# A change to a kernel

A Trainium2 kernel in raw Bass. Each change is traced through the code before it is run; then its result is given, and at the end why.

## The inputs

The reference program's inputs, by name, type and shape:

~~~text
L0_attn_in_features: float32 [32, 256, 128]
L0_attn_Wq: float32 [128, 128]
L0_attn_Wk: float32 [128, 128]
L0_attn_Wv: float32 [128, 128]
L0_attn_Wo: float32 [128, 128]
L0_ffn_integration_weight: float32 [128]
L0_ffn_mu: float32 [128]
L0_ffn_router_w1: float32 [128, 32]
L0_ffn_router_b1: float32 [32]
L0_ffn_router_w2: float32 [32, 8]
L0_ffn_router_b2: float32 [8]
L0_ffn_halt_w1: float32 [128, 32]
L0_ffn_halt_b1: float32 [32]
L0_ffn_halt_w2: float32 [32, 1]
L0_ffn_halt_b2: float32 [1]
L0_ffn_expert_w1: float32 [8, 256, 64]
L0_ffn_expert_b1: float32 [8, 64]
L0_ffn_expert_w2: float32 [8, 64, 384]
L0_ffn_expert_b2: float32 [8, 384]
L0_ffn_shared_w1: float32 [256, 64]
L0_ffn_shared_b1: float32 [64]
L0_ffn_shared_w2: float32 [64, 384]
L0_ffn_shared_b2: float32 [384]
L0_ffn_shared_weight: float32 []
L0_ffn_refine_w1: float32 [128, 256]
L0_ffn_refine_b1: float32 [256]
L0_ffn_refine_w2: float32 [256, 128]
L0_ffn_refine_b2: float32 [128]
L1_attn_time_maa_x: float32 [1, 1, 128]
L1_attn_time_maa_rg: float32 [1, 1, 128]
L1_attn_time_maa_wa: float32 [1, 1, 128]
L1_attn_time_maa_k: float32 [1, 1, 128]
L1_attn_time_maa_v: float32 [1, 1, 128]
L1_attn_time_maa_w1: float32 [128, 128]
L1_attn_time_maa_w2: float32 [4, 32, 128]
L1_attn_time_decay: float32 [1, 1, 128]
L1_attn_time_decay_w1: float32 [128, 64]
L1_attn_time_decay_w2: float32 [64, 128]
L1_attn_time_faaaa: float32 [1, 1, 2, 64]
L1_attn_time_aaaaa: float32 [1, 1, 128]
L1_attn_time_aaa_w1: float32 [128, 16]
L1_attn_time_aaa_w2: float32 [16, 128]
L1_attn_time_kkk_w1: float32 [128, 16]
L1_attn_time_kkk_w2: float32 [16, 128]
L1_attn_gate_w1: float32 [128, 128]
L1_attn_gate_w2: float32 [128, 128]
L1_attn_ma_w1: float32 [128, 16]
L1_attn_ma_w2: float32 [16, 128]
L1_attn_time_misc_a: float32 [1, 1, 128]
L1_attn_mk_w1: float32 [128, 16]
L1_attn_mk_w2: float32 [16, 128]
L1_attn_time_misc_k: float32 [1, 1, 128]
L1_attn_w_receptance: float32 [128, 128]
L1_attn_w_key: float32 [128, 128]
L1_attn_w_value: float32 [128, 128]
L1_attn_w_output: float32 [128, 128]
L1_attn_ln_w: float32 [128]
L1_attn_ln_b: float32 [128]
L1_ffn_conf_w: float32 [8, 128]
L1_ffn_conf_b: float32 [8]
L1_ffn_gate_w: float32 [8, 512, 128]
L1_ffn_up_w: float32 [8, 512, 128]
L1_ffn_down_w: float32 [8, 128, 512]
L1_ffn_wealth: float32 [8]
~~~

## The kernel

This version passes the check below. Parts that the changes do not touch are left out, as marked.

~~~python
from contextlib import ExitStack
from itertools import islice
import numpy as np
import concourse.bass as bass
from concourse import mybir
F32 = mybir.dt.float32
F32R = mybir.dt.float32r
BF16 = mybir.dt.bfloat16
U32 = mybir.dt.uint32
ALU = mybir.AluOpType
ACT = mybir.ActivationFunctionType
AX = mybir.AxisListType
# ... lines 13 to 27 left out
        self.e, self.at = e, {}
    def wait_ge(self, signal=None, *event):
        if signal is not None and not isinstance(self.e, Counting):
            n = signal.count[event]
            if n > self.at.get(signal.sem.name, 0):
                self.e.wait_ge(signal.sem, n)
                self.at[signal.sem.name] = n
class Counting:
    def then_inc(self, *a):
        return self
# ... lines 38 to 46 left out
        self.ids, self.n, self.at, self.before, self.given = list(ids), 0, {}, {}, {}
        self.held = {}
    def take(self, *use):
        i = self.ids[self.n % len(self.ids)]
        self.n += 1
        self.at[use], self.before[use] = i, self.held.get(i)
        self.held[i] = use
        return i
    def give(self, use, signal, *event):
        self.given[use] = (signal, *event)
    def free(self, *use):
        old = self.before[use]
        return self.given.get(old, ()) if old is not None else ()
# ... lines 60 to 65 left out
        self.ps = ctx.enter_context(nc.psum_tensor("ps", [128, 8, 512], F32))[:, :, :]
# ... lines 67 to 91 left out
        out, at = {}, 0
# ... lines 93 to 137 left out
def stage_a(c):
    ps, xT = c.ps, c.xT
# ... lines 140 to 160 left out
    zero = c.new_signal("a_zero")
# ... lines 162 to 167 left out
    misc = c.banks([4, 5])
# ... lines 169 to 180 left out
    def pool(pool):
        pool.e.memset(va, 0.0).then_inc(*zero("va"))
        pool.e.memset(nm, 0.0).then_inc(*zero("nm"))
# ... lines 184 to 297 left out
    def act(act):
# ... lines 299 to 306 left out
        def prep(u, s):
# ... lines 308 to 337 left out
            elif s == 11:
                k = misc.at.get(("wv", u), 0)
                act.wait_ge(feat, u, "wv")
                act.wait_ge(zero, "va")
# ... lines 342 to 361 left out
    def dve(dve):
# ... lines 363 to 414 left out
        def nm_split(b, h):
# ... lines 416 to 424 left out
            dve.wait_ge(zero, "nm")
# ... lines 426 to 465 left out
    p.update(wq=by_head(x["L0_attn_Wq"].T), wk=by_head(x["L0_attn_Wk"].T), wv=x["L0_attn_Wv"].T, wo=wo,
             ones=np.tile(np.kron(np.eye(4, dtype=np.float32), np.ones((1, 8), np.float32)).reshape(1, 128), (128, 1)))
    return stack(p, LAYOUT["A"])
PAIRS, SUBS, MACROS, ROW_B = 28, 92, 23, 131
# ... lines 470 to 480 left out
def top_two(dve, done, sc, desc, r, tmp, wide=(128, 64, 8)):
# ... lines 482 to 484 left out
    dbc = desc.rearrange("p (a e) -> p a e", a=1).broadcast_to(wide)
    def one(i, src, mx, oh):
        at = tmp[:, :, 2 + 4 * i:3 + 4 * i]
        dve.e.tensor_reduce(mx, src, AX.X, ALU.max).then_inc(*done(i, "max"))
        dve.wait_ge(done, i, "max")
        dve.e.tensor_tensor(cand, src, mx.broadcast_to(wide), ALU.is_equal).then_inc(*done(i, "eq"))
# ... lines 491 to 495 left out
        dve.e.tensor_tensor(oh, cand, at.broadcast_to(wide), ALU.is_equal).then_inc(*done(i, "hot"))
# ... lines 497 to 504 left out
def two_weights(dve, done, exped, r, tmp, event=("exp",)):
# ... lines 506 to 513 left out
        self.c, self.w, self.xc, self.sq, self.misc, self.out = c, w, xc, sq, misc, out
# ... lines 515 to 571 left out
def stage_b(c):
    ps, xT = c.ps, c.xT
# ... lines 574 to 585 left out
    hr = sb1([128, 2, 512])
# ... lines 587 to 600 left out
    x0, x1, v1, x2 = sb([128, 3, 512]), sb([128, 2, 512]), sb([128, 2, 512]), sb([128, 3, 512])
# ... lines 602 to 604 left out
    GP, L, G, U = sb([128, 2, 3, 512]), sb([128, 3, 512]), sb([128, 3, 512]), sb([128, 3, 512])
# ... lines 606 to 613 left out
    misc = c.banks([6, 7])
# ... lines 615 to 636 left out
    pairs = c.aps["wP"]
# ... lines 638 to 644 left out
    def sp(sp):
        sp.wait_ge(c.ended, "A")
        sp.wait_ge(tabled, "table")
        def weights(i):
# ... lines 649 to 651 left out
            for s in range(4):
                n = 4 * i + s
                own = sp.e.value_load(table[0:1, 1, n:n + 1], min_val=0, max_val=(PAIRS - 1) * 128)
                sp.e.dma_start(pw[:, i % HELD, s, :], pairs[bass.ds(own, 128), :]).then_inc(
# ... lines 656 to 659 left out
        for i in range(MACROS):
# ... lines 661 to 673 left out
            sp.e.dma_start(part, empty[:, 0:lot * ROW].rearrange("p (a k) -> p a k", a=1).broadcast_to(list(part.shape))
# ... lines 675 to 686 left out
    def pe(pe):
# ... lines 688 to 702 left out
        def score(bt):
# ... lines 704 to 708 left out
            for j in range(4):
                m = pe.e.matmul(own[:, :, j, :], hr[:, z, sub(j)], w["rw2"], start=False, stop=True,
# ... lines 711 to 734 left out
        def bring(i, _):
# ... lines 736 to 741 left out
            for n in range(2):
                k = misc.take("cb", i, n)
                pe.wait_ge(*misc.free("cb", i, n))
                for s in range(4):
                    m = pe.e.matmul(ps[:, k, sub(s)], xin[:, i % X_DEEP, s, 129 + n:130 + n].broadcast_to([128, 128]),
                                    w["ident"], start=(s == 0), stop=True, skip_group_check=True)
                m.then_inc(*cb_pe(i, n))
        def hidden(i, it):
            xi, wi = tile(x0, i) if it == 0 else x1[:, i % 2, :], pw[:, i % HELD, :, :]
# ... lines 751 to 826 left out
    def act(act):
# ... lines 828 to 837 left out
        def feel(bt):
# ... lines 839 to 842 left out
            act.e.activation(hr[:, bt % 2, :], ps[:, hidden_r.at.get((bt,), 0), :], ACT.Gelu,
# ... lines 844 to 882 left out
        def centre(i, it):
# ... lines 884 to 891 left out
            act.e.activation(xm[:, it, :], x1[:, i % 2, :] if it else tile(x0, i), ACT.Identity,
# ... lines 893 to 895 left out
        def soft(i, it):
            k, to = trio.at.get(("three", i, it, 1), 0), L if it else GP[:, 1, :, :]
# ... lines 898 to 927 left out
    def dve(dve):
# ... lines 929 to 934 left out
        dve.e.tensor_tensor(rf2.rearrange("p (m n) -> p m n", m=2), w["rf2"].rearrange("p (m n) -> p m n", m=2),
                            w["iw"].rearrange("p (m n) -> p m n", m=1).broadcast_to([128, 2, 128]), ALU.mult)
# ... lines 937 to 945 left out
        def choose(bt):
# ... lines 947 to 957 left out
            for e in range(7):
                m = dve.e.tensor_tensor(many[:, at:at + 7 - e, :], sel[:, e + 1:8, :],
                                        sel[:, e:e + 1, :].broadcast_to([128, 7 - e, 16]), ALU.mult)
# ... lines 961 to 968 left out
            if bt:
                dve.wait_ge(ranked, bt, "own")
                dve.e.tensor_tensor(prior, prior, run.rearrange("p (g j) -> p g j", j=1).broadcast_to([128, PAIRS, 16]),
# ... lines 972 to 976 left out
        def place(bt):
# ... lines 978 to 981 left out
            dve.e.tensor_tensor(upto, ps[:, k, 0:448].rearrange("p (g j) -> p g j", j=16),
                                w["base"].rearrange("p (g j) -> p g j", j=1).broadcast_to([128, PAIRS, 16]),
# ... lines 984 to 1027 left out
        by_sub = lambda v, n: v.rearrange("p (i a) -> p i a", a=1).broadcast_to([128, SUBS, n])
        by_key = lambda v, n: v.rearrange("p (a g) -> p a g", a=1).broadcast_to([128, SUBS, n])
        six, begun = (past[:, 0, :, 0:6], past[:, 0, :, 8:14]), tb[:, 5, :]
# ... lines 1031 to 1037 left out
        dve.e.tensor_reduce(begun, past[:, 1, :, :], AX.X, ALU.add).then_inc(*tabled("begun"))
        dve.wait_ge(tabled, "begun")
        dve.e.scalar_tensor_tensor(out=begun, in0=begun, scalar=-128.0, in1=w["count128"], op0=ALU.mult,
                                   op1=ALU.add).then_inc(*tabled("within"))
        dve.wait_ge(tabled, "within")
        dve.e.scalar_tensor_tensor(out=begun, in0=owner, scalar=float(AREA), in1=begun, op0=ALU.mult,
# ... lines 1044 to 1064 left out
        dve.e.tensor_copy(table[:, 0, :], begun)
        dve.e.tensor_copy(table[:, 1, :], tb[:, 4, :]).then_inc(*tabled("table"))
        dve.wait_ge(scattered)
        def bring(i, _):
# ... lines 1069 to 1073 left out
            dve.e.tensor_copy(tile(x0, i), ps[:, k, :]).then_inc(*x_dve(i))
# ... lines 1075 to 1081 left out
        def soft(i, it):
            k, to = trio.at.get(("three", i, it, 1), 0), L if it else GP[:, 1, :, :]
# ... lines 1084 to 1088 left out
            if it:
                dve.wait_ge(halt, i, it, "xm")
                dve.e.tensor_tensor(L, L, xm[:, 1:2, :].broadcast_to(one3), ALU.mult).then_inc(*upd(i, 1, "xm"))
# ... lines 1092 to 1094 left out
        def gates(i, it):
            if it == 0:
# ... lines 1097 to 1113 left out
                dve.e.tensor_tensor(GP[:, :, 0, :], GP[:, :, 0, :],
                                    hx.rearrange("p (a n) -> p a n", a=1).broadcast_to(two),
# ... lines 1116 to 1120 left out
                dve.e.scalar_tensor_tensor(out=x1[:, i % 2, :], in0=GP[:, 0, 0, :], scalar=-0.025, in1=tile(x0, i),
# ... lines 1122 to 1125 left out
            vb = vh.rearrange("p (a n) -> p a n", a=1).broadcast_to(one3)
# ... lines 1127 to 1132 left out
            dve.e.tensor_tensor(L, U, L, ALU.subtract).then_inc(*upd(i, 1, "next"))
            dve.wait_ge(upd, i, 1, "next")
            dve.e.tensor_tensor(L[:, 1:3, :], L[:, 1:3, :], cb[:, i % 3, :, :], ALU.mult).then_inc(*upd(i, 1, "c"))
            dve.wait_ge(gate, i, 1, 2)
            dve.wait_ge(upd, i, 1, "c")
            dve.e.scalar_tensor_tensor(out=G, in0=G, scalar=1.0, in1=L, op0=ALU.add,
# ... lines 1139 to 1174 left out
    def pool(pool):
        pool.wait_ge(c.ended, "A")
        pool.e.memset(empty, 0.0).then_inc(*blank("zero"))
        pool.wait_ge(blank, "zero")
# ... lines 1179 to 1190 left out
        pool.e.memset(hs[96:128, :, :], 0.0).then_inc(*ones("zero"))
        pool.wait_ge(ones, "zero")
        pool.e.memset(hs[96:97, :, :], 1.0).then_inc(*ones("h"))
        pool.wait_ge(ones, "h")
        def bring(i, _):
            if i >= 3:
                pool.wait_ge(three_s, i - 3, 1, 2)
            pool.e.tensor_copy(hots[:, i % 3, :].rearrange("p (s n) -> p s n", n=128),
                               hot[:, 4 * i:4 * i + 4].rearrange("p (s n) -> p s n", n=1)
                               .broadcast_to([128, 4, 128])).then_inc(*x_pool(i, "hot"))
# ... lines 1201 to 1203 left out
            pool.e.tensor_tensor(own, own, fixed.rearrange("p (s n) -> p s n", s=1).broadcast_to([128, 4, 128]),
# ... lines 1205 to 1217 left out
def pack_b(x):
# ... lines 1219 to 1225 left out
    p.update(rw1=np.concatenate([np.concatenate([z(128, 32 * q), f("router_w1"), z(128, 96 - 32 * q)], 1)
                                  for q in range(4)], 1), rb1=col(np.tile(f("router_b1"), 4)), rw2=np.concatenate([np.concatenate([z(32, 8 * q), f("router_w2"), z(32, 24 - 8 * q)], 1) for q in range(4)], 0),
             rb2=np.concatenate([np.tile(f("router_b2"), 16)[None], z(127, 128)], 0), desc=rows(np.arange(8, 0, -1)))
# ... lines 1229 to 1236 left out
    p["hw2"] = np.concatenate([z(64, 128), np.broadcast_to(f("halt_w2"), (32, 128)), z(32, 128)], 0)
    p["hb2"] = np.broadcast_to(f("halt_b2"), (128, 1))
    p["sw"] = np.broadcast_to(f("shared_weight"), (128, 1))
# ... lines 1240 to 1252 left out
    f = lambda n: x["L0_ffn_" + n]
    w1, b1, w2 = f("expert_w1"), f("expert_b1"), f("expert_w2")
    out = []
    for a in range(8):
        for b in range(a + 1, 8):
            out.append(np.concatenate([w1[a][0:128], w1[b][0:128], w1[a][128:256], w1[b][128:256],
                                       np.concatenate([w2[a], w2[b]], 0),
                                       np.concatenate([b1[a], b1[b]]).reshape(128, 1)], 1))
    return np.ascontiguousarray(np.concatenate(out, 0))
LAYOUT["C"] = [("mean", 128, 128), ("ident", 128, 128), ("eps", 128, 1), ("one", 128, 1), ("bones", 128, 128), ("bmean", 128, 128),
               ("masks", 128, 5 * 32), ("imask", 128, 32), ("reset", 128, 512),
               ("mw1", 128, 128), ("mw2", 128, 512), ("maa", 128, 5), ("td", 128, 1), ("fa", 128, 1),
               ("ab", 128, 3), ("wr", 128, 128), ("wk", 128, 128), ("wv", 128, 128), ("wo", 128, 128),
               ("gw1", 128, 128), ("gw2", 128, 128), ("waw1", 128, 128), ("kw1", 128, 128),
               ("waw2", 128, 384), ("kw2", 128, 256), ("lnw", 128, 1), ("lnb", 128, 1), ("gneps", 128, 1),
               ("k10ln2", 128, 1),
               ("cw", 128, 8), ("cbias", 128, 32), ("ones", 128, 128), ("wealth", 128, 8), ("desc", 128, 8),
# ... lines 1270 to 1278 stand in the diff
             "L": [(u, half) for u in range(16) for half in range(2)][1:],
             "S": [(u,) for u in range(16)]}
    at = {name: 0 for name in lanes}
    pace = {name: 0.0 for name in lanes}
    begun = {k: 0 for k in range(-4, 64)}
    done = {("E", 0), ("L", 0, 0)}
    def ready(name):
        if not lanes[name]:
            return False
        u = lanes[name][0][0]
        if name == "E":
# ... lines 1290 to 1296 stand in the diff
        at[name] += 1
        if name == "S" and at[name] == WRITTEN:
            done.add(("x", *lanes[name][0]))
        if at[name] == STEPS[name]:
            done.add((name, *lanes[name].pop(0)))
            at[name] = 0
        return step
    for n in range(STEPS["E"]):
        yield "E", 0, n
    for n in range(STEPS["L"]):
        yield "L", 0, 0, n
    active, k = [], 0
    while k < 64 or active:
        if k < 64 and (not active or (len(active) == 1 and begun[active[0]] >= HALFWAY)):
            while ("L", k // 4, k % 4 // 2) not in done:
                for name in ("L", "E", "S"):
                    if ready(name):
# ... lines 1314 to 1317 left out
        for a in list(active):
            yield "I", a, begun[a]
            begun[a] += 1
            if begun[a] == STEPS["I"]:
                active.remove(a)
            for name in lanes:
                pace[name] = min(pace[name] + PACE[name], 1.0 + PACE[name])
# ... lines 1325 to 1327 left out
    while lanes["S"]:
        yield advance("S")
def by(v, n):
    return v.rearrange("p (b n) -> p b n", n=n)
def stage_c(c):
    ps, xT = c.ps, c.xT
# ... lines 1334 to 1344 left out
    G = sb([128, 3, 16])
    Sx = sb([128, 3, 2, 64])
    LB = sb([128, 4, 2, 512])
    AR = sb([128, 5, 4, 2, 64])
    aR, rT = sb([128, 512]), sb([128, 2, 512])
    aT, bH, kH = (sb([128, 512]) for _ in range(3))
    MT = sb([128, 2, 2, 4, 32])
    TM = sb([128, 2, 4, 128])
    R = sb([128, 2, 2, 128])
    X1, AV, TT = sb([128, 2, 2, 32]), sb([128, 2, 2, 64]), sb([128, 2, 2, 32])
    Z = sb([128, 2, 2, 2, 3, 32])
# ... lines 1356 to 1365 left out
    tb = by(spare[:, 16 * TILES:19 * TILES], TILES)
    te = by(spare[:, 19 * TILES:19 * TILES + 16], 8)
    heads = (slice(0, 64), slice(64, 128))
    pairs, misc = c.banks([0, 2]), c.banks([4, 5, 6, 7])
    zero, hb_s = c.new_signal("c_zero"), c.new_signal("c_half_bias")
    e_pe, e_act, e_dve, e_pool = (c.new_signal(f"c_feat_{n}") for n in ("pe", "act", "dve", "pool"))
    l_act, l_dve, l_pool = (c.new_signal(f"c_level_{n}") for n in ("act", "dve", "pool"))
    i_pe, i_act, i_dve = (c.new_signal(f"c_chunk_{n}") for n in ("pe", "act", "dve"))
# ... lines 1374 to 1377 left out
    def levels_free(e, u, half):
        if u:
            e.wait_ge(i_pe, 4 * (u - 1) + 2 * half + 1, "tp")
    def levels_ready(e, u, half):
        e.wait_ge(e_dve, u, "G")
        e.wait_ge(l_act, u, half, "end")
        e.wait_ge(l_dve, u, half, "end")
        e.wait_ge(l_pool, u, half, "kh")
        e.wait_ge(l_pool, u, half, "e2", 3)
# ... lines 1387 to 1399 left out
    def pe(pe):
        pe.wait_ge(c.ended, "B")
        pe.wait_ge(c.loaded_c)
        def hold(k, n):
            pe.e.matmul(ps[:, k, 0:n], w["bones"], w["reset"][:, 0:n], start=True, stop=True, skip_group_check=True)
# ... lines 1405 to 1408 left out
        def feat(u, s):
# ... lines 1410 to 1435 left out
            elif s == 13:
                pe.wait_ge(e_act, u, "9a")
                pe.wait_ge(e_act, u, "9b")
                pe.wait_ge(zero, "c")
                one(u, "kk", w["kw2"][:, 0:128], P[9])
                one(u, "s0", w["waw2"][:, 128:256], P[8])
                one(u, "s1", w["waw2"][:, 256:384], P[8])
                one(u, "s2", w["kw2"][:, 128:256], P[9])
            elif s == 14:
                one(u, "dw", w["waw2"][:, 0:128], P[8])
            elif s == 19:
                pe.wait_ge(e_act, u, "kk2")
                one(u, "n", w["bones"], P[3])
        def chunk(k, s):
            u, tile, y = k // 4, k % 4, k % 2
            z, cols = u % 3, slice(k % 4 * 128, k % 4 * 128 + 128)
            mtv, quads = MT[:, y, :, :, :], [slice(32 * i, 32 * i + 32) for i in range(4)]
# ... lines 1453 to 1463 stand in the diff
                            ts = slice(tile * 128 + 32 * i, tile * 128 + 32 * i + 32)
                            for h, hr in enumerate(heads):
# ... lines 1466 to 1488 stand in the diff
                for h, q in own:
                    m = pe.e.matmul(ps[q, b, h * 64 + 32:h * 64 + 64], mtv[q, h, 0, :], X1[q, y, h, :], start=False,
                                    stop=True, skip_group_check=True)
                m.then_inc(*i_pe(k, "z", 1))
                b = misc.take("av", k)
                pe.wait_ge(i_act, k, "tm")
                pe.wait_ge(*misc.free("av", k))
                for h, q in own:
# ... lines 1497 to 1509 stand in the diff
                    pe.e.matmul(new[q, h, lo:2, :], old[q, h, 2, :], old[q, h, lo:2, :], start=(h == 0), stop=False,
                                skip_group_check=True)
                for h, q in own:
                    pe.e.matmul(new[q, h, 2, :], old[q, h, 0, :], old[q, h, 2, :], start=False, stop=True,
                                skip_group_check=True)
                for h, q in own:
# ... lines 1516 to 1525 stand in the diff
                for h, q in own:
# ... lines 1527 to 1537 stand in the diff
                for h, q in own:
# ... lines 1539 to 1545 stand in the diff
                pe.wait_ge(*pairs.free("bd", k, 1))
                hold(b, 256)
                pe.wait_ge(i_act, k, "ap")
                pe.wait_ge(i_dve, k, "lev", 5)
                block = [(ch, h, quads[ch]) for ch in range(4) for h in range(2)]
                for ch, h, tr in block:
                    pe.e.matmul(ps[heads[h], ch, 0:64], R[tr, y, h, 0:64], TM[tr, y, 2, heads[h]], start=True,
                                stop=True, skip_group_check=True)
                for ch, h, tr in block:
                    pe.e.matmul(ps[heads[h], ch, 128:160], R[tr, y, h, 0:64], mtv[tr, h, 1, :], start=False, stop=True,
                                skip_group_check=True)
                for ch, h, tr in block:
                    pe.e.matmul(ps[heads[h], ch, 64:128], TM[tr, y, 2, heads[h]], R[tr, y, h, 64:128],
                                start=False, stop=False, skip_group_check=True)
                for ch, h, tr in block:
                    pe.e.matmul(ps[heads[h], ch, 64:128], TM[tr, y, 3, heads[h]], TM[tr, y, 1, heads[h]],
                                start=False, stop=True, skip_group_check=True)
                for ch, h, tr in block:
                    pe.e.matmul(ps[heads[h], ch, 160:192], TM[tr, y, 1, heads[h]], mtv[tr, h, 3, :], start=False,
                                stop=False, skip_group_check=True)
                for ch, h, tr in block:
                    m = pe.e.matmul(ps[heads[h], ch, 160:192], R[tr, y, h, 64:128], mtv[tr, h, 1, :], start=False,
                                    stop=True, skip_group_check=True)
                m.then_inc(*i_pe(k, "bd"))
        def state(u, s):
            z, s = u % 2, s - 1
            if 0 <= s <= 6:
                ck = s + 1
                cur = Sx[:, s % 3, :, :]
                if ck < 7:
                    k = misc.take("s", u, ck)
                    pe.wait_ge(*misc.free("s", u, ck))
                    hold(k, 256)
                pe.wait_ge(s_dve, u, "S", s)
                if ck < 7:
                    pe.wait_ge(i_act, 4 * u + 3, "bd")
                    for b in range(2):
                        for hr in heads:
                            m = pe.e.matmul(ps[hr, k, b * 64:b * 64 + 64], BN[hr, z, ck, b, 0:64], cur[hr, b, :],
# ... lines 1585 to 1596 left out
            elif s == 8:
                k = misc.take("fc", u)
                pe.wait_ge(*misc.free("fc", u))
                hold(k, 256)
# ... lines 1601 to 1628 left out
            elif s == 18:
                k = misc.take("rl", u)
                pe.wait_ge(*misc.free("rl", u))
                hold(k, 256)
# ... lines 1633 to 1643 left out
            elif s == 22:
                k = misc.take("rk", u)
                pe.wait_ge(*misc.free("rk", u))
                hold(k, 256)
# ... lines 1648 to 1652 left out
        for step in steps_c():
            if step[0] == "E":
                feat(*step[1:])
            elif step[0] == "I":
                chunk(*step[1:])
            elif step[0] == "S":
# ... lines 1659 to 1663 left out
    def act(act):
# ... lines 1665 to 1673 left out
        def feat(u, s):
# ... lines 1675 to 1715 left out
            elif s == 12:
                tbl(EXP_TANH)
                act.wait_ge(e_pe, u, "xk")
                act.wait_ge(zero, "ranks")
# ... lines 1720 to 1757 left out
        def level(u, half, s):
            z, hc = u % 2, slice(half * 256, half * 256 + 256)
            if s == 1:
                act.wait_ge(l_dve, u, half, "E")
                act.e.activation(toend, toend, ACT.Exp).then_inc(*l_act(u, half, "E"))
            elif 3 <= s <= 14 and s % 3 == 1:
                li = (s - 3) // 3
                act.wait_ge(l_dve, u, half, "d", li)
                act.e.activation(Dm[:, li % 2, :], Dm[:, li % 2, :], ACT.Exp).then_inc(*l_act(u, half, "f", li))
            elif s == 16:
                tl = slice(2 * half, 2 * half + 2)
                aRight = aR[:, hc].rearrange("p (b k n) -> p b k n", k=2, n=1)[:, :, 1, :]
                act.wait_ge(e_dve, u, "a")
                levels_free(act, u, half)
                act.e.activation(AR[:, 4, tl, 0, :].rearrange("p t (b n) -> p t b n", n=1),
                                 aRight.rearrange("p (t b) n -> p t b n", t=2),
                                 ACT.Copy).then_inc(*l_act(u, half, "end"))
# ... lines 1775 to 1788 stand in the diff
                                 ACT.Copy).then_inc(*i_act(k, "z", 1))
                misc.give(("z", k, 1), i_act, k, "z", 1)
                b = misc.at.get(("av", k), 0)
# ... lines 1792 to 1816 stand in the diff
                act.e.activation(by(Y[:, z, cols], 32), ps[:, 0:4, 160:192], ACT.Copy).then_inc(*i_act(k, "q"))
                act.e.activation(BN[:, z, c_:c_ + 4, tile // 2, :], ps[:, 0:4, 0:128],
                                 ACT.Copy).then_inc(*i_act(k, "bd"))
                for i in range(2):
                    pairs.give(("bd", k, i), i_act, k, "bd")
        def state(u, s):
            s -= 1
            if s == 9:
                tbl(NLE)
                act.wait_ge(s_dve, u, "yc")
                act.e.activation(fin[1], fin[0], ACT.Square).then_inc(*s_act(u, "sq"))
            elif s == 10:
                tbl(NLE)
                k = misc.at.get(("fv", u), 0)
                act.wait_ge(s_pe, u, "fv")
                act.e.activation(fin[1], ps[:, k, :], ACT.Ln, bias=w["gneps"]).then_inc(*s_act(u, "ln"))
                misc.give(("fv", u), s_act, u, "ln")
# ... lines 1834 to 1847 left out
            elif s == 18:
# ... lines 1849 to 1857 left out
                act.e.activation(row[:, 0, :, 0:128], by(ps[:, k, :], 128), ACT.Copy).then_inc(*r_act(u, "row"))
# ... lines 1859 to 1862 left out
        do = dict(E=feat, L=level, I=chunk, S=state)
        for step in steps_c():
            do[step[0]](*step[1:])
    def dve(dve):
# ... lines 1867 to 1869 left out
        def feat(u, s):
# ... lines 1871 to 1880 left out
            elif s == 2:
# ... lines 1882 to 1884 left out
                xn3, xx3 = by(P[0], 256), by(P[1], 256)
# ... lines 1886 to 1912 left out
                dve.wait_ge(e_pool, u, "mix", 3)
                dve.e.tensor_scalar(P[0], bank("dw"), w["td"], -0.5, ALU.add, ALU.add)
                dve.e.tensor_scalar(P[1], bank("dw"), w["td"], -40.0, ALU.add, ALU.max).then_inc(*e_dve(u, "dw"))
                misc.give(("e", u, "dw"), e_dve, u, "dw")
            elif s == 16:
                dve.wait_ge(e_act, u, "wln")
                dve.e.tensor_scalar(P[1], P[1], -1.0, -0.5, ALU.mult, ALU.add).then_inc(*e_dve(u, "sp"))
                dve.wait_ge(e_dve, u, "sp")
                dve.e.tensor_tensor(P[0], P[0], P[1], ALU.min).then_inc(*e_dve(u, "w"))
            elif s == 19:
                dve.wait_ge(e_pe, u, "n")
                dve.e.tensor_scalar(P[3], bank("n"), 1e-24, None, ALU.max).then_inc(*e_dve(u, "n"))
                misc.give(("e", u, "n"), e_dve, u, "n")
            elif s == 21:
                dve.wait_ge(e_act, u, "nrs")
                last_levels_read(dve, u)
                dve.e.scalar_tensor_tensor(out=aR, in0=P[4], scalar=-1.0, in1=P[3], op0=ALU.mult,
# ... lines 1930 to 1936 stand in the diff
                dve.e.scalar_tensor_tensor(out=P[6], in0=P[5], scalar=-1.0, in1=P[6], op0=ALU.add,
                                           op1=ALU.mult).then_inc(*e_dve(u, "ma1"))
                dve.wait_ge(e_dve, u, "ma1")
                dve.e.tensor_tensor(P[6], P[5], P[6], ALU.subtract).then_inc(*e_dve(u, "ma2"))
                dve.wait_ge(e_dve, u, "ma2")
                dve.e.tensor_tensor(P[2], P[2], P[6], ALU.mult).then_inc(*e_dve(u, "k1"))
            elif s == 23:
                dve.wait_ge(e_pool, u, "wmk")
                dve.e.tensor_scalar(P[7], P[7], 0.0, None, ALU.min).then_inc(*e_dve(u, "mk"))
            elif s == 25:
                dve.wait_ge(e_act, u, "mk")
                dve.wait_ge(e_dve, u, "k1")
                feat_free(dve, u)
                dve.e.tensor_tensor(kB[:, z, :], P[2], P[7], ALU.mult).then_inc(*e_dve(u, "k"))
            elif s == 26:
                dve.wait_ge(e_dve, u, "w")
# ... lines 1953 to 1956 left out
        def level(u, half, s):
            z, hc = u % 3, slice(half * 256, half * 256 + 256)
            Wh, past = W[:, hc], level_before(u, half)
            aRh, bRh, rh = aR[:, hc], bR2[:, u % 2, hc], rB[:, z, hc]
            if s == 0:
                levels_free(dve, u, half)
                dve.wait_ge(e_dve, u, "W")
                if past[0] >= 0:
                    dve.wait_ge(l_pool, *past, "kh")
                dve.e.tensor_copy(by(aT[:, hc], 32)[:, :, 0:1], by(aRh, 32)[:, :, 0:1])
                dve.e.tensor_tensor(by(toend, 32), by(Wh, 32)[:, :, 31:32].broadcast_to([128, 8, 32]), by(Wh, 32),
                                    ALU.subtract).then_inc(*l_dve(u, half, "E"))
            elif 3 <= s <= 16 and (s % 3 != 1 or s == 16) and s != 15:
                li = min((s - 3) // 3, 4)
                hs = HS[li]
                v = lambda t: t.rearrange("p (b k n) -> p b k n", k=2, n=hs)
                bl = lambda t: t.rearrange("p (b n) -> p b n", n=2 * hs)
                by4 = lambda t: t.rearrange("p (t b) n -> p t b n", t=2)
                tl = slice(2 * half, 2 * half + 2)
                dm = Dm[:, li % 2, :] if li < 4 else F1[:, hc]
                aro, rro = (AR[:, li, tl, kind, :].rearrange("p t (b n) -> p t b n", n=hs) for kind in range(2))
                if s % 3 == 0:
                    mid = bl(Wh)[:, :, hs - 1:hs].broadcast_to([128, 256 // (2 * hs), hs])
                    dve.wait_ge(e_dve, u, "W")
                    if li >= 2:
                        dve.wait_ge(l_pool, u, half, "e2", li - 2)
                    elif past[0] >= 0:
                        dve.wait_ge(l_pool, *past, "e2", li + 2)
                    dve.e.tensor_tensor(v(dm)[:, :, 0, :], mid, v(Wh)[:, :, 0, :], ALU.subtract)
                    dve.e.tensor_tensor(v(dm)[:, :, 1, :], v(Wh)[:, :, 1, :], mid,
                                        ALU.subtract).then_inc(*l_dve(u, half, "d", li))
                else:
                    dve.wait_ge(*((l_act, u, half, "f", li) if li < 4 else (e_act, u, "F")))
                    dve.wait_ge(zero, "c")
                    levels_free(dve, u, half)
                    if li < 4:
                        dve.e.tensor_tensor(v(LB[:, li, 0, hc])[:, :, 0, :], v(bRh)[:, :, 0, :], v(dm)[:, :, 0, :],
                                            ALU.mult)
                        dve.e.tensor_tensor(aro, by4(v(aRh)[:, :, 1, :]), by4(bl(dm)[:, :, hs - 1:2 * hs - 1]), ALU.mult)
                    m = dve.e.tensor_tensor(rro, by4(v(rh)[:, :, 1, :]), by4(v(dm)[:, :, 1, :]), ALU.mult)
                    m.then_inc(*l_dve(u, half, *(("es", li) if li < 4 else ("end",))))
        def chunk(k, s):
# ... lines 1999 to 2010 stand in the diff
                    src = both[:, :, 32 * li:32 * li + 32]
                    if li < 5:
                        hs = HS[li]
                        out = mtq.rearrange("p q (b k n) -> p q b k n", k=2, n=hs)[:, :, :, 1, :]
                        src = src.rearrange("p q (b n) -> p q b n", n=hs)
                        msk = w["masks"][:, li * 32:li * 32 + 32].rearrange("p (q b n) -> p q b n", q=1, n=hs)
                        msk = msk.broadcast_to([128, 4, 32 // hs, hs])
                    else:
                        out = mtq[:, :, 32:64]
                        msk = by(w["imask"], 32).broadcast_to([128, 4, 32])
# ... lines 2021 to 2035 stand in the diff
                                    ALU.add).then_inc(*i_dve(k, "q"))
        def state(u, s):
            z, z3 = u % 2, u % 3
            A, Bf, Cf = fin
            gv = G[:, z3, :].rearrange("p (b c) -> p b c", b=2)
            s -= 1
            if s < 0:
                dve.wait_ge(i_act, 4 * u + 3, "bd")
                if u:
                    dve.wait_ge(s_pe, u - 1, "y", 7, 1)
                dve.e.tensor_copy(Sx[:, 0, :, :], BN[:, z, 0, :, 64:128]).then_inc(*s_dve(u, "S", 0))
            elif s <= 6:
                ck = s + 1
                cur, nxt = Sx[:, s % 3, :, :], Sx[:, ck % 3, :, :]
                if ck < 7:
                    k = misc.at.get(("s", u, ck), 0)
                    dve.wait_ge(s_dve, u, "S", s)
# ... lines 2053 to 2057 left out
                    dve.e.tensor_tensor(nxt, cur, gv[:, :, ck:ck + 1].broadcast_to([128, 2, 64]),
# ... lines 2059 to 2063 left out
                    dve.e.tensor_tensor(nxt, nxt, by(ps[:, k, 0:128], 64), ALU.add).then_inc(*s_dve(u, "S", ck))
                    misc.give(("s", u, ck), s_dve, u, "S", ck)
                for h in range(2):
                    rows, k = slice(64 * h, 64 * h + 64), misc.at.get(("y", u, ck, h), 0)
                    yv = by(Y[:, z, :], 256)[rows, :, ck * 32:ck * 32 + 32]
                    dve.wait_ge(s_pe, u, "y", ck, h)
                    dve.wait_ge(i_act, 4 * u + 3, "q")
                    dve.e.tensor_tensor(yv, yv, by(ps[rows, k, 0:64], 32), ALU.add).then_inc(*s_dve(u, "y", ck, h))
# ... lines 2072 to 2128 left out
            elif s == 21:
# ... lines 2130 to 2138 left out
                if u:
                    dve.wait_ge(r_dve, u, "own")
                    dve.e.tensor_tensor(prior, prior, run.rearrange("p (e j) -> p e j", j=1).broadcast_to([128, 8, 4]),
# ... lines 2142 to 2146 left out
            elif s == 22:
                dve.wait_ge(r_pe, u, "rank")
                dve.e.tensor_tensor(slot, by(ps[:, misc.at.get(("rk", u), 0), 0:32], 4), by(w["base4"], 4),
# ... lines 2150 to 2175 left out
        def each(v):
            return v.rearrange("p (a e) -> p a e", a=1).broadcast_to([128, 4, 8])
        def best(u, i, src, hot):
# ... lines 2179 to 2181 left out
            dve.e.tensor_tensor(cand, src, top.broadcast_to([128, 4, 8]), ALU.is_equal).then_inc(*r_dve(u, "eq", i))
# ... lines 2183 to 2187 left out
            dve.e.tensor_tensor(hot, cand, first.broadcast_to([128, 4, 8]), ALU.is_equal).then_inc(*r_dve(u, "hot", i))
        do = dict(E=feat, L=level, I=chunk, S=state)
# ... lines 2190 to 2193 left out
        tiles = lambda v: v.rearrange("p (a e) -> p a e", a=1).broadcast_to([128, TILES, 8])
# ... lines 2195 to 2204 left out
        dve.e.tensor_tensor(cmp[:, 0, :, :], w["count"].rearrange("p (i a) -> p i a", a=1)
                            .broadcast_to([128, TILES, 8]), tiles(last), ALU.is_ge).then_inc(*tabled("past"))
# ... lines 2207 to 2225 left out
    def pool(pool):
        pool.wait_ge(c.ended, "B")
        pool.e.memset(LB, 0.0)
        pool.e.memset(P[9], 0.0).then_inc(*zero("ranks"))
        pool.e.memset(MT, 0.0).then_inc(*zero("c"))
# ... lines 2231 to 2240 left out
        def level(u, half, s):
            z, hc = u % 3, slice(half * 256, half * 256 + 256)
            aRh, bRh, rh, kh = aR[:, hc], bR2[:, u % 2, hc], rB[:, z, hc], kB[:, z, hc]
            Fh = F[:, hc]
            if s == 0:
                pool.wait_ge(e_act, u, "F")
                levels_free(pool, u, half)
                if u >= 2:
                    pool.wait_ge(i_dve, 4 * (u - 2) + 2 * half + 1, "q")
                pool.e.tensor_tensor(by(aT[:, hc], 32)[:, :, 1:32], by(aRh, 32)[:, :, 1:32], by(Fh, 32)[:, :, 0:31],
                                     ALU.mult)
                pool.e.tensor_tensor(rT[:, u % 2, hc], rh, Fh, ALU.mult)
            elif s == 2:
                pool.wait_ge(l_act, u, half, "E")
                pool.e.tensor_tensor(bH[:, hc], bRh, toend, ALU.mult)
                pool.e.tensor_tensor(kH[:, hc], kh, toend, ALU.mult).then_inc(*l_pool(u, half, "kh"))
            elif 3 <= s <= 14 and s % 3 == 2:
                li = (s - 3) // 3
                v = lambda t: t.rearrange("p (b k n) -> p b k n", k=2, n=HS[li])
                pool.wait_ge(l_act, u, half, "f", li)
                pool.e.tensor_tensor(v(LB[:, li, 1, hc])[:, :, 0, :], v(kh)[:, :, 0, :],
                                     v(Dm[:, li % 2, :])[:, :, 0, :], ALU.mult).then_inc(*l_pool(u, half, "e2", li))
# ... lines 2263 to 2276 left out
        for step in steps_c():
            if step[0] == "E":
                feat(*step[1:])
            elif step[0] == "L":
                level(*step[1:])
            elif step[0] == "S":
                state(*step[1:])
    return dict(pe=pe, act=act, dve=dve, pool=pool)
def pack_c(x):
# ... lines 2286 to 2298 left out
    p["imask"] = np.tile(np.eye(32, dtype=np.float32), (4, 1))
# ... lines 2300 to 2307 left out
    p.update(wr=f("w_receptance").T, wk=f("w_key").T, wv=f("w_value").T, wo=f("w_output").T,
             gw1=f("gate_w1"), gw2=f("gate_w2"), lnw=col(f("ln_w")), lnb=col(f("ln_b")),
             gneps=np.full((128, 1), 0.00064, np.float32), k10ln2=np.full((128, 1), 10 * np.log(2), np.float32))
# ... lines 2311 to 2318 left out
    p.update(cw=g("conf_w").T, cbias=np.concatenate([np.tile(g("conf_b"), 4)[None], z(127, 32)], 0),
             ones=np.ones((128, 128), np.float32), wealth=every(g("wealth")), desc=every(np.arange(8, 0, -1)),
             before=(i[:, None] < i[None, :]).astype(np.float32), reset4=every(i[0:32] % 4 != 0),
             base4=every(i[0:32] // 4 * AREA), count=every(np.arange(TILES)),
             count512=every(np.arange(TILES) * SLOTS_D),
             place=place.reshape(128, 128).astype(np.uint32).view(np.float32))
# ... lines 2325 to 2329 left out
def prepare(c, sb):
# ... lines 2331 to 2343 left out
    pairs = areas.rearrange("n p (a m) -> n p a m", m=8 * ROW_B)
    rest = c.xB[PAIRS * AREA:ROWS_B, :].rearrange("(p k) c -> p k c", p=128)
    def sp(sp):
# ... lines 2347 to 2359 left out
        for n in range(14):
            sp.e.dma_start(pairs[n], empty.rearrange("p (a m) -> p a m", a=1).broadcast_to([128, 16, 8 * ROW_B])
                           ).then_inc(*c.paired("area", n))
        sp.e.dma_start(rest, empty[:, 0:ROW_B].rearrange("p (k c) -> p k c", k=1).broadcast_to([128, SUBS, ROW_B])
                       ).then_inc(*c.paired("rest"))
    def pool(pool):
        pool.e.memset(empty, 0.0).then_inc(*blank("zero"))
        pool.wait_ge(blank, "zero")
# ... lines 2368 to 2402 left out
def stage_d(c):
    ps, xT = c.ps, c.xT
# ... lines 2405 to 2414 left out
    gb, ub, acc, misc = c.banks([2, 3]), c.banks([4, 5]), c.banks([0, 1]), c.banks([6, 7])
# ... lines 2416 to 2517 left out
    def dve(dve):
# ... lines 2519 to 2544 left out
        def back(i, _):
# ... lines 2546 to 2549 left out
            dve.e.tensor_tensor(yr[:, i % 2, :, :], ps[:, k, :].rearrange("p (s n) -> p s n", n=128),
                                xin[:, i % DEEP, :, 129:130].broadcast_to([128, 4, 128]), ALU.mult).then_inc(*y_dve(i))
# ... lines 2552 to 2590 left out
    ps, xT = c.ps, c.xT
# ... lines 2592 to 2598 left out
    misc = c.banks([2, 3, 4, 5, 6, 7])
# ... lines 2600 to 2718 left out
def kernel(**inputs):
# ... lines 2720 to 2726 left out
    aps = {k: nc.dram_tensor("in_" + k, a.shape, F32, kind="ExternalInput").ap() for k, a in arrays.items()}
    aps["out"] = nc.dram_tensor("out_0", (NT, D), F32, kind="ExternalOutput").ap()
# ... lines 2729 to 2731 left out
~~~

## The check

Each version is built for the chip and then run in the instruction-level simulator with its race detector on. The run must end, and the outputs must be finite and agree with the reference within bounds. A version can fail by a data race, a semaphore race, a deadlock, NaN or inf, wrong values, a read of memory that it has not written, or a refusal by the build. The simulator fills memory that was never written with NaN and refuses most reads of bytes that still belong to an earlier tile.

## Change 1, to the kernel above

~~~diff
--- before.py
+++ after.py
@@ -1270,9 +1270,9 @@
                ("before", 128, 128), ("reset4", 128, 32), ("base4", 128, 32), ("place", 128, 128),
                ("count", 128, 39), ("count512", 128, 39)]
 HS = (16, 8, 4, 2, 1)
-HALFWAY = 4
-STEPS = {"E": 29, "L": 17, "I": 9, "S": 35}
-PACE = {"E": 1.05, "L": 1.2, "S": 1.2}
+HALFWAY = 5
+STEPS = {"E": 29, "L": 17, "I": 10, "S": 35}
+PACE = {"E": 0.9, "L": 1.05, "S": 1.05}
 WRITTEN = 16
 def steps_c():
     lanes = {"E": [(u,) for u in range(1, 16)],
@@ -1290,7 +1290,7 @@
             return (at["E"] < 9 or u < 3 or ("x", u - 3) in done) and (at["E"] < 21 or ("L", u - 1, 1) in done)
         if name == "L":
             k = 4 * (u - 1) + 2 * lanes["L"][0][1] + 1
-            return ("E", u) in done and (k < 0 or begun[k] >= 2)
+            return ("E", u) in done and (k < 0 or begun[k] >= 3)
         return begun[4 * u + 3] == STEPS["I"]
     def advance(name):
         step = (name, *lanes[name][0], at[name])
@@ -1453,11 +1453,12 @@
             own = [(h, q) for h in range(2) for q in quads]
             def turn(n):
                 return Z[:, y, n % 2, :, :, :]
-            if s == 0:
-                b = pairs.take("lev", k)
-                levels_ready(pe, u, tile // 2)
-                pe.wait_ge(*pairs.free("lev", k))
-                for li in range(6):
+            if s <= 1:
+                b = pairs.take("lev", k, s)
+                if s == 0:
+                    levels_ready(pe, u, tile // 2)
+                pe.wait_ge(*pairs.free("lev", k, s))
+                for li in range(3 * s, 3 * s + 3):
                     for j in range(2):
                         at = j * 256 + li * 32
                         for i, q in enumerate(quads):
@@ -1466,23 +1467,24 @@
                                 lhs = LB[hr, li, j, ts] if li < 4 else (bR2[hr, u % 2, ts] if j == 0 else kB[hr, z, ts])
                                 if li < 5:
                                     m = pe.e.matmul(by(ps[q, b + h, at:at + 32], 16), lhs,
-                                                    AR[hr, li, tile, :, 16 * i:16 * i + 16], start=(li == 0 and j == 0),
+                                                    AR[hr, li, tile, :, 16 * i:16 * i + 16], start=(li % 3 == 0 and j == 0),
                                                     stop=True, skip_group_check=True)
                                 else:
                                     m = pe.e.matmul(ps[q, b + h, at:at + 32], lhs, rB[hr, z, ts], start=False, stop=True,
                                                     skip_group_check=True)
-                m.then_inc(*i_pe(k, "lev"))
-            elif s == 1:
+                m.then_inc(*i_pe(k, "lev", s))
+            elif s == 2:
                 b = misc.take("tp", k)
                 pe.wait_ge(*misc.free("tp", k))
                 hold(b, 128)
                 for n, src in enumerate((aT[:, cols], vB[:, z, cols], bH[:, cols], kH[:, cols])):
                     m = pe.e.transpose(ps[:, b, n * 128:n * 128 + 128], src, w["ident"])
                 m.then_inc(*i_pe(k, "tp"))
-            elif s == 2:
+            elif s == 3:
                 b = misc.take("z", k, 1)
+                pe.wait_ge(*misc.free("z", k, 1))
+                hold(b, 256)
                 pe.wait_ge(i_dve, k, "x0")
-                pe.wait_ge(*misc.free("z", k, 1))
                 for h, q in own:
                     pe.e.matmul(ps[q, b, h * 64:h * 64 + 32], X1[q, y, h, :], mtv[q, h, 0, :], start=(h == 0), stop=True,
                                 skip_group_check=True)
@@ -1497,13 +1499,14 @@
                     m = pe.e.matmul(ps[q, b, h * 64:h * 64 + 64], mtv[q, h, 2, :], TM[q, y, 1, h * 64:h * 64 + 64],
                                     start=(h == 0), stop=True, skip_group_check=True)
                 m.then_inc(*i_pe(k, "av"))
-            elif s <= 5:
-                n = s - 2
+            elif s <= 6:
+                n = s - 3
                 b, old = misc.take("z", k, n + 1), turn(n)
+                pe.wait_ge(*misc.free("z", k, n + 1))
+                hold(b, 256)
                 if n == 1:
                     pe.wait_ge(i_dve, k, "p0")
                 pe.wait_ge(i_act, k, "z", n)
-                pe.wait_ge(*misc.free("z", k, n + 1))
                 new = ps[:, b, 0:192].rearrange("p (h a n) -> p h a n", h=2, a=3)
                 lo = 0 if n < 3 else 1
                 for h, q in own:
@@ -1516,10 +1519,11 @@
                     m = pe.e.matmul(new[q, h, 1, :], w["imask"][q, :], old[q, h, 1, :], start=False, stop=True,
                                     skip_group_check=True)
                 m.then_inc(*i_pe(k, "z", n + 1))
-            elif s == 6:
+            elif s == 7:
                 b, old = misc.take("tt", k), turn(4)
+                pe.wait_ge(*misc.free("tt", k))
+                hold(b, 256)
                 pe.wait_ge(i_act, k, "z", 4)
-                pe.wait_ge(*misc.free("tt", k))
                 for h, q in own:
                     pe.e.matmul(ps[q, b, h * 32:h * 32 + 32], old[q, h, 2, :], old[q, h, 1, :], start=(h == 0), stop=False,
                                 skip_group_check=True)
@@ -1527,11 +1531,12 @@
                     m = pe.e.matmul(ps[q, b, h * 32:h * 32 + 32], w["imask"][q, :], old[q, h, 1, :], start=False,
                                     stop=True, skip_group_check=True)
                 m.then_inc(*i_pe(k, "tt"))
-            elif s == 7:
+            elif s == 8:
                 b = misc.take("ap", k)
+                pe.wait_ge(*misc.free("ap", k))
+                hold(b, 256)
                 pe.wait_ge(i_act, k, "tt")
                 pe.wait_ge(i_act, k, "av")
-                pe.wait_ge(*misc.free("ap", k))
                 for h, q in own:
                     pe.e.matmul(ps[q, b, h * 128:h * 128 + 64], TT[q, y, h, :], TM[q, y, 0, h * 64:h * 64 + 64],
                                 start=(h == 0), stop=True, skip_group_check=True)
@@ -1539,7 +1544,7 @@
                     m = pe.e.matmul(ps[q, b, h * 128 + 64:h * 128 + 128], TT[q, y, h, :], AV[q, y, h, :], start=False,
                                     stop=True, skip_group_check=True)
                 m.then_inc(*i_pe(k, "ap"))
-            elif s == 8:
+            elif s == 9:
                 b = pairs.take("bd", k, 0)
                 pairs.take("bd", k, 1)
                 pe.wait_ge(*pairs.free("bd", k, 0))
@@ -1775,14 +1780,14 @@
         def chunk(k, s):
             u, tile, y = k // 4, k % 4, k % 2
             z, cols = u % 2, slice(k % 4 * 128, k % 4 * 128 + 128)
-            if s == 1:
+            if s == 2:
                 b = misc.at.get(("tp", k), 0)
                 act.wait_ge(i_pe, k, "tp")
                 if k >= 2:
                     act.wait_ge(i_pe, k - 2, "bd")
                 act.e.activation(TM[:, y, :, :], by(ps[:, b, :], 128), ACT.Copy).then_inc(*i_act(k, "tm"))
                 misc.give(("tp", k), i_act, k, "tm")
-            elif s == 2:
+            elif s == 3:
                 b = misc.at.get(("z", k, 1), 0)
                 act.wait_ge(i_pe, k, "z", 1)
                 act.e.activation(Z[:, y, 1, :, 0:3:2, :], ps[:, b, 0:128].rearrange("p (h a n) -> p h a n", h=2, a=2),
@@ -1792,25 +1797,25 @@
                 act.wait_ge(i_pe, k, "av")
                 act.e.activation(AV[:, y, :, :], by(ps[:, b, 0:128], 64), ACT.Copy).then_inc(*i_act(k, "av"))
                 misc.give(("av", k), i_act, k, "av")
-            elif 3 <= s <= 5:
-                n = s - 1
+            elif 4 <= s <= 6:
+                n = s - 2
                 b, lo = misc.at.get(("z", k, n), 0), 0 if n < 4 else 1
                 act.wait_ge(i_pe, k, "z", n)
                 act.e.activation(Z[:, y, n % 2, :, lo:3, :],
                                  ps[:, b, 0:192].rearrange("p (h a n) -> p h a n", h=2, a=3)[:, :, lo:3, :],
                                  ACT.Copy).then_inc(*i_act(k, "z", n))
                 misc.give(("z", k, n), i_act, k, "z", n)
-            elif s == 6:
+            elif s == 7:
                 b = misc.at.get(("tt", k), 0)
                 act.wait_ge(i_pe, k, "tt")
                 act.e.activation(TT[:, y, :, :], by(ps[:, b, 0:64], 32), ACT.Copy).then_inc(*i_act(k, "tt"))
                 misc.give(("tt", k), i_act, k, "tt")
-            elif s == 7:
+            elif s == 8:
                 b = misc.at.get(("ap", k), 0)
                 act.wait_ge(i_pe, k, "ap")
                 act.e.activation(R[:, y, :, :], by(ps[:, b, 0:256], 128), ACT.Copy).then_inc(*i_act(k, "ap"))
                 misc.give(("ap", k), i_act, k, "ap")
-            elif s == 8:
+            elif s == 9:
                 c_ = (tile % 2) * 4
                 act.wait_ge(i_dve, k, "q")
                 unit_free(act, u)
@@ -1930,7 +1935,7 @@
                                            op1=ALU.mult).then_inc(*e_dve(u, "a"))
                 dve.wait_ge(e_dve, u, "a")
                 if u >= 2:
-                    dve.wait_ge(i_pe, 4 * (u - 2) + 3, "lev")
+                    dve.wait_ge(i_pe, 4 * (u - 2) + 3, "lev", 1)
                 dve.e.scalar_tensor_tensor(out=bR, in0=aR, scalar=-1.0, in1=P[5], op0=ALU.mult,
                                            op1=ALU.mult).then_inc(*e_dve(u, "b"))
             elif s == 22:
@@ -1999,12 +2004,13 @@
             u, tile, y = k // 4, k % 4, k % 2
             z, cols = u % 2, slice(k % 4 * 128, k % 4 * 128 + 128)
             mtv = MT[:, y, :, :, :]
-            if s == 0:
-                b = pairs.at.get(("lev", k), 0)
-                dve.wait_ge(i_pe, k, "lev")
-                dve.wait_ge(zero, "c")
-                if k >= 2:
-                    dve.wait_ge(i_pe, k - 2, "bd")
+            if s <= 1:
+                b = pairs.at.get(("lev", k, s), 0)
+                dve.wait_ge(i_pe, k, "lev", s)
+                if s == 0:
+                    dve.wait_ge(zero, "c")
+                    if k >= 2:
+                        dve.wait_ge(i_pe, k - 2, "bd")
                 both = ps[:, b:b + 2, :].rearrange("p h (j n) -> p (h j) n", j=2)
                 mtq = mtv.rearrange("p h (j a) n -> p (h j) (a n)", j=2)
                 def level(li):
@@ -2021,15 +2027,18 @@
                     if li:
                         dve.wait_ge(i_dve, k, "lev", li - 1)
                     dve.e.copy_predicated(out, msk.bitcast(U32), src).then_inc(*i_dve(k, "lev", li))
-                for li in range(5):
+                for li in (range(3), (3, 4))[s]:
                     level(li)
-                dve.wait_ge(i_dve, k, "lev", 4)
-                dve.e.transpose(X1[:, y, :, :], mtv[:, :, 0, :]).then_inc(*i_dve(k, "x0"))
-                dve.e.tensor_tensor(Z[:, y, 1, :, 1, :], mtv[:, :, 0, :], by(w["imask"], 32).broadcast_to([128, 2, 32]),
-                                    ALU.add).then_inc(*i_dve(k, "p0"))
-                level(5)
-                pairs.give(("lev", k), i_dve, k, "lev", 5)
-            elif s == 8:
+                if s == 0:
+                    pairs.give(("lev", k, 0), i_dve, k, "lev", 2)
+                if s == 1:
+                    dve.wait_ge(i_dve, k, "lev", 4)
+                    dve.e.transpose(X1[:, y, :, :], mtv[:, :, 0, :]).then_inc(*i_dve(k, "x0"))
+                    dve.e.tensor_tensor(Z[:, y, 1, :, 1, :], mtv[:, :, 0, :],
+                                        by(w["imask"], 32).broadcast_to([128, 2, 32]), ALU.add).then_inc(*i_dve(k, "p0"))
+                    level(5)
+                    pairs.give(("lev", k, 1), i_dve, k, "lev", 5)
+            elif s == 9:
                 dve.wait_ge(i_pe, k, "bd")
                 unit_free(dve, u)
                 dve.e.tensor_tensor(by(Q[:, z, cols], 32), ps[:, 0:4, 128:160], by(rT[:, z, cols], 32),
~~~

### Trace

1. The hunks, in order.
- Constants: HALFWAY 4→5, `STEPS["I"]` 9→10, PACE lowered; this alters the interleave on all engines.
- `ready("L")`: `begun[k] >= 2` becomes `>= 3`.
- PE chunk: "lev" splits into s=0 (li 0..2) and s=1 (li 3..5), each with its own `pairs.take("lev", k, s)` (banks 0-1 or 2-3); `start` at `li % 3 == 0 and j == 0`; event `i_pe(k,"lev",s)`.
- PE steps are renumbered by one: tp=2, z1/av=3, z2..z4=4..6, tt=7, ap=8, bd=9. `hold(b, 256)` is added after the `misc.free` wait for z1, z2..z4, tt, ap (banks 4-7).
- ACT chunk is renumbered by one.
- DVE feat: the wait before writing `bR` names ("lev", 1).
- DVE chunk: levels 0..2 at s=0, levels 3, 4, x0, p0, 5 at s=1; two `pairs.give` calls.

2. Renumbering. PE `s <= 6` gives `n = s - 3` = 1, 2, 3 and events ("z", 2..4). ACT `4 <= s <= 6` gives `n = s - 2` = 2, 3, 4 and gives back the same uses. tt, ap and bd sit at 7, 8, 9 on both engines, and DVE "q" at 9. The event names pair up.

3. Accumulation flags of the split. At s=1 the first matmuls are li=3, j=0, with `start` true for every quadrant i and head h: one per bank `b + h` × quadrant q. The Trainium skill, PSUM — Partial Sum Buffer, states that such a matmul clears the written-bits of the whole bank on its quadrants. Later matmuls write columns 352, 128, 384, 160, 416 (32 wide), disjoint from 96 and from each other, so each overwrites. DVE `level(li)` reads `both[:, :, 32*li:32*li+32]`, which are the columns written in the pair taken for that s. At s=0 the columns are 0, 32, 64 and 256, 288, 320. No unwritten column is read.

4. Interleave of chunks. Chunk k+1 joins when `len(active) == 1 and begun[active[0]] >= 5`. Chunk 0 runs steps 0..4 alone, then rounds run (k,5)(k+1,0), (k,6)(k+1,1), (k,7)(k+1,2), (k,8)(k+1,3), (k,9)(k+1,4). After that k is removed, `begun[k+1]` is 5, and k+2 joins at once. The last chunk, 63, finishes alone.

5. Slots of `pairs` (ids 0, 2). The takes run lev(0,0)→0, lev(0,1)→2, lev(1,0)→0, lev(1,1)→2, bd(0,0)→0, bd(0,1)→2, lev(2,0)→0, lev(2,1)→2, bd(1,0)→0, bd(1,1)→2. Every later group has an even count, so `b` of bd stays 0, as `ps[heads[h], ch, ...]` over banks 0..3 needs. Is each reuse ordered?
- lev(1,0) waits `i_dve(0,"lev",2)`, the last read of banks 0-1 at s=0, with levels 0 and 1 chained by `dve.wait_ge(i_dve, k, "lev", li - 1)`.
- lev(1,1) waits `i_dve(0,"lev",5)`.
- bd(0) waits `pairs.free("bd",k,0)` and `("bd",k,1)`, which are `i_dve(1,"lev",2)` and `i_dve(1,"lev",5)`, both emitted earlier in the step order.
- lev(2,0) and lev(2,1) wait `i_act(0,"bd")`, and ACT had waited `i_dve(k,"q")`.
Every reuse carries its wait, and every producer comes earlier in the common order.

6. Does PE writing banks 2-3 at s=1 meet DVE reading at s=0? DVE then reads `ps[:, 0:2, :]` only, so the banks differ. MT writes of chunk k at s=0 keep `dve.wait_ge(i_pe, k - 2, "bd")`. bd(k-2) is issued the round before (k,0), and s=1 follows on the same DVE queue behind that wait. level(3) waits ("lev", 2), which exists from s=0.

7. Inputs of lev at s=1. `levels_ready` is waited at s=0 on the PE queue, so LB[3], AR[4], bR2, kB and rB are covered for s=1 as well. Can L overwrite LB or AR early? `levels_free` waits `i_pe(4*(u-1)+2*half+1, "tp")`, emitted at s=2, after both lev halves. The Trainium skill, TensorE: Matmul & The Clock Gate, states that matmuls finish in program order, so "tp" covers s=1. `begun[k] >= 3` places tp ahead of L in the step order. For u=0, half 1, k=-1 and `k < 0` holds. The `bR` write now waits the later half, which holds the li=5 read of `bR2`. The writes of kB and rB wait in `feat_free`, whose body is left out.

8. The added `hold(b, 256)`. It writes `ps[:, b, 0:256]` on 128 partitions with start, after the `misc.free` wait, from SBUF operands `bones` and `reset` loaded under `c.loaded_c`; the form is legal. It sets the written-bits on those columns. Does a later `start=False` matmul add onto the hold's data? In z1, tt, ap and z2..z4 the h=0 matmuls of the first loop carry `start=(h == 0)` for each of the four q, clearing the bank on all four quadrants before any `start=False` write. The h=1 and later writes then overwrite, and deliberate sums (`imask` onto `new[q,h,1,:]`) add onto real products. ACT reads only columns that those matmuls write: 0:128, 0:192 or lo:3, 0:64, 0:256. The values are unchanged.

9. Neighbours of the hold on PE. The hold uses all 128 rows, and the next matmuls are 32-row tiles into the same bank. The PSUM page warns that writes from different row tiles of one tiling mode into one bank × quadrant collide. The hold spans every row group, so it does not share the array with them as a disjoint tile. The four small tiles write different quadrants. At lev s=1, heads 0 and 1 go to banks `b` and `b+1`; the preceding s=0 writes sit in the other pair.

10. Slots of `misc` under the new interleave. Every printed take waits on `misc.free`, which yields an empty tuple if the earlier holder has not been given. Chunk uses (tp, z, av, tt, ap) are given within their own step. Lane uses that hold a bank over several steps could be overtaken by four takes. Per round two chunks take at most three banks ((k,8) ap with (k+1,3) z1 and av), as many as before the change. With PACE for E at 0.9, some chunk steps are followed by no E step, so more chunk takes can fall between two E steps. Whether an E or S bank is held across steps, for instance "dw" taken at step 14, is decided in left-out lines. The printed pairs "n" (step 19) and ("s", u, ck) take and give within one step.

11. Scheduler end. `ready("S")` compares with `STEPS["I"]`, now 10. The loop before each join forces L, E and S until the level is done, and `while lanes["S"]` drains the rest. The slower pace delays lane steps but drops none.

12. Weighing. No printed line shows a fault: events pair, slot parity holds, the holds are cancelled by `start=(h == 0)`. The riskiest new access is the s=1 matmul group into banks 2-3, closed by `pe.wait_ge(*pairs.free("lev", k, s))` with `i_act(k-2,"bd")` or `i_dve(0,"lev",5)` behind it. The remaining risk, from the shifted interleave on `misc`, lies in unprinted lines. The forecast is that the version passes.

Verdict before the run: it passes the check (chance of passing: 77 in 100).

### Result

The version passed the check.

## Why change 1 passed

A near version failed with a data race:

~~~text
PsumBankConflict: PSUM bank conflict (core 0): DVE READ(ps) and the earlier PE WRITE(ps) both use PSUM bank 0, partitions 0-31, and nothing orders them: the earlier instruction is PE instruction #8572 and engine DVE is only synchronized with PE instructions through #8547.
Prior Instruction I-10133 :  PE Matmult out=[dt.float32@ps_set+384:[[4096, 32], [1, 32]]] in=[dt.float32@t105_set+2048:[[2560, 64], [64, 2], [1, 16]], dt.float32@t95_set:[[1536, 64], [1, 32]]] start_tensor_calc=False stop_tensor_calc=True tile_size=(64, 32) tile_position=(0, 0) 
[cut]
~~~

From that version to this one:

~~~diff
--- before.py
+++ after.py
@@ -1455,9 +1455,8 @@
                 return Z[:, y, n % 2, :, :, :]
             if s <= 1:
+                b = pairs.take("lev", k, s)
                 if s == 0:
-                    pairs.take("lev", k)
                     levels_ready(pe, u, tile // 2)
-                    pe.wait_ge(*pairs.free("lev", k))
-                b = pairs.at.get(("lev", k), 0)
+                pe.wait_ge(*pairs.free("lev", k, s))
                 for li in range(3 * s, 3 * s + 3):
                     for j in range(2):
@@ -1469,5 +1468,5 @@
                                 if li < 5:
                                     m = pe.e.matmul(by(ps[q, b + h, at:at + 32], 16), lhs,
-                                                    AR[hr, li, tile, :, 16 * i:16 * i + 16], start=(li == 0 and j == 0),
+                                                    AR[hr, li, tile, :, 16 * i:16 * i + 16], start=(li % 3 == 0 and j == 0),
                                                     stop=True, skip_group_check=True)
                                 else:
@@ -2007,5 +2006,5 @@
             mtv = MT[:, y, :, :, :]
             if s <= 1:
-                b = pairs.at.get(("lev", k), 0)
+                b = pairs.at.get(("lev", k, s), 0)
                 dve.wait_ge(i_pe, k, "lev", s)
                 if s == 0:
@@ -2031,4 +2030,6 @@
                 for li in (range(3), (3, 4))[s]:
                     level(li)
+                if s == 0:
+                    pairs.give(("lev", k, 0), i_dve, k, "lev", 2)
                 if s == 1:
                     dve.wait_ge(i_dve, k, "lev", 4)
@@ -2037,5 +2038,5 @@
                                         by(w["imask"], 32).broadcast_to([128, 2, 32]), ALU.add).then_inc(*i_dve(k, "p0"))
                     level(5)
-                    pairs.give(("lev", k), i_dve, k, "lev", 5)
+                    pairs.give(("lev", k, 1), i_dve, k, "lev", 5)
             elif s == 9:
                 dve.wait_ge(i_pe, k, "bd")
~~~

The weakest place is the split of "lev": PE runs s=1 as soon as its queue allows, while DVE, released by `dve.wait_ge(i_pe, k, "lev", s)` for s=0, still reads levels 0..2.

The near version kept one pair per chunk, `b = pairs.at.get(("lev", k), 0)`, so both halves used the same banks with no PE wait between them. The message names PE write I-10133, `ps_set+384`, bank 0, partitions 0-31, `start_tensor_calc=False`. Column 384 is `at = 1*256 + 4*32`: li=4, j=1, head 0, an s=1 matmul. The read is not printed, but the counts place it: the write is PE instruction #8572 and DVE is synchronized through #8547, 25 earlier, and this write is the 25th matmul of s=1 (16 for li=3, 8 for li=4 with j=0, then this one). DVE had thus waited only for the last matmul of s=0, and its PSUM reads there are the `copy_predicated` calls over columns 0..95 and 256..351. The bytes are disjoint, yet the message rejects the pair, and the Trainium skill, PSUM — Partial Sum Buffer, states that two engines on one bank × quadrant collide even on disjoint columns. Before the split, one "lev" event followed all six levels, which ordered every read.

`b = pairs.take("lev", k, s)` sends s=0 to banks 0-1 and s=1 to banks 2-3, and `pe.wait_ge(*pairs.free("lev", k, s))` orders each reuse against the gives of the earlier holder. `start=(li % 3 == 0 and j == 0)` clears the written-bits of the second pair; omitting it alone was not run. The pass is a simulator result.

The trace in hindsight. Steps 5 and 6 decided it: the slot order and the different banks for s=0 reads and s=1 writes, exactly the near version's fault.

Step 10 counted right: the five rounds take 1, 1, 2, 3 and 1 banks, so "at most three banks" holds; "as many as before" also holds. Step 12 is incomplete rather than false: for chunk 0 `pairs.free` yields no wait at s=1, as the slot has no earlier holder. One claim of step 5 is false: bd does not need `b` to be 0. It takes both slots and waits on both, its matmuls name banks 0..3 directly, and `b` serves only `hold(b, 256)`; the kernel before the change took three slots per chunk, so `b` alternated between 0 and 2, and it passed.

Step 7 (`feat_free`) and step 10 (lane banks on `misc`) rested on left-out lines; the pass settles both for the simulator. Step 9 rested on a guess about row-tile overlap; the chip was not run.

To carry over. When a group of matmuls is split so that a reader starts after the first half, check that the second half writes another PSUM bank × quadrant or waits for that reader, since disjoint columns do not help. Check also that the new bank gets its own `start` matmul and its own give.
